# A change to a kernel

A Trainium2 kernel in raw Bass. Each change is traced through the code before it is run; then its result is given, and at the end why.

## The inputs

The reference program's inputs, by name, type and shape:

~~~text
L0_attn_x: float32 [2, 2048, 256]
L0_attn_Wq: float32 [256, 256]
L0_attn_Wk: float32 [256, 256]
L0_attn_Wv: float32 [256, 512]
L0_attn_Wg: float32 [256, 512]
L0_attn_Wgk1: float32 [256, 16]
L0_attn_Wgk2: float32 [16, 256]
L0_attn_bgk2: float32 [256]
L0_attn_Wo: float32 [512, 256]
L0_attn_g_norm_weight: float32 [128]
L0_ffn_Wr: float32 [256, 8]
L0_ffn_W1: float32 [8, 256, 384]
L0_ffn_W2: float32 [8, 384, 256]
L0_ffn_W3: float32 [8, 256, 384]
L1_attn_ln_gamma: float32 [256]
L1_attn_ln_beta: float32 [256]
L1_attn_W_in: float32 [256, 1024]
L1_attn_conv_w: float32 [512, 1, 4]
L1_attn_conv_b: float32 [512]
L1_attn_A_log: float32 [16]
L1_attn_B_mat: float32 [16, 512]
L1_attn_C_mat: float32 [512, 16]
L1_attn_D_vec: float32 [512]
L1_attn_Wd: float32 [512, 512]
L1_attn_bd: float32 [512]
L1_attn_W_out: float32 [512, 256]
L1_ffn_Wq: float32 [2048, 256]
L1_ffn_keys: float32 [8, 128, 2, 128]
L1_ffn_W_in: float32 [512, 256]
L1_ffn_W_out: float32 [256, 512]
L1_ffn_in_a: float32 [4096, 256]
L1_ffn_in_b: float32 [4096, 512]
L1_ffn_out_a: float32 [4096, 512]
L1_ffn_out_b: float32 [4096, 256]
L2_attn_W_ret: float32 [256, 256]
L2_attn_b_ret: float32 [256]
L2_attn_ln1_scale: float32 [256]
L2_attn_ln1_bias: float32 [256]
L2_attn_W1: float32 [256, 1024]
L2_attn_b1: float32 [1024]
L2_attn_W2: float32 [1024, 256]
L2_attn_b2: float32 [256]
L2_attn_ln2_scale: float32 [256]
L2_attn_ln2_bias: float32 [256]
L2_ffn_k0: bool [512, 1024]
L2_ffn_k1: bool [1024, 1024]
L2_ffn_k2: bool [1024, 256]
L2_ffn_s0: float32 []
L2_ffn_s1: float32 []
L2_ffn_s2: float32 []
L3_attn_q_proj_weight: float32 [256, 256]
L3_attn_k_proj_weight: float32 [256, 256]
L3_attn_v_proj_weight: float32 [256, 256]
L3_attn_o_proj_weight: float32 [256, 256]
L3_ffn_theta: float32 [256, 256]
L3_ffn_phi: float32 [256, 256]
L3_ffn_theta_noise: float32 [256, 256]
L3_ffn_phi_noise: float32 [256, 256]
~~~

## The kernel

This version passes the check below. Parts that the changes do not touch are left out, as marked.

~~~python
from contextlib import ExitStack
import concourse.bass as bass
from concourse import mybir
ALU = mybir.AluOpType
ACT = mybir.ActivationFunctionType
F32 = mybir.dt.float32
F32R = mybir.dt.float32r
BF16 = mybir.dt.bfloat16
U32 = mybir.dt.uint32
I32 = mybir.dt.int32
U8 = mybir.dt.uint8
AX = mybir.AxisListType
T = 4096
NB = 8
BW = 512
# ... lines 16 to 21 left out
        self.sem, self.by, self.n, self.at, self.known = sem, by, 0, {}, False
    def tick(self, *key):
        self.n += self.by
        self.at[key] = self.n
        return self.sem, self.by
    def has(self, *key):
        if not self.known or any(isinstance(k, int) and k < 0 for k in key):
            return self.sem, self.at.get(key, 0) if self.known else 0
        return self.sem, self.at[key]
# ... lines 31 to 33 left out
        return self.sem, max(self.at.values(), default=0)
# ... lines 35 to 39 left out
class Banks:
    def __init__(self, tiles):
        self.tiles, self.slot, self.before, self.empty = tiles, {}, {}, {}
# ... lines 43 to 45 left out
    def fill(self, *key, keep=False):
# ... lines 47 to 49 left out
        self.slot[key], self.before[key], self.last[i] = i, self.last[i], key
# ... lines 51 to 55 left out
    def freed(self, *key):
        return [s.has(*k) for s, k in self.empty.get(self.before[key], [])]
    def tile(self, *key):
        return self.tiles[self.slot.get(key, 0)]
    def emptied(self, step, *key):
        if (step, key) not in self.empty.setdefault(key, []):
            self.empty[key].append((step, key))
        return step.tick(*key)
class Mute:
    def then_inc(self, *_):
        return self
# ... lines 67 to 75 left out
    def wait_ge(self, sem, value):
        if self.eng is not None and value > self.seen.get(id(sem), 0):
            self.seen[id(sem)] = value
            self.eng.wait_ge(sem, value)
# ... lines 80 to 124 left out
def build(nc, d, out):
    ctx = ExitStack()
    with ctx:
# ... lines 128 to 140 left out
        def banks(tiles):
            rings.append(Banks(tiles))
# ... lines 143 to 145 left out
        PS = [PAIR[i // 2][:, i % 2, :] for i in range(8)]
# ... lines 147 to 182 left out
        def x_before(n):
            return latest.get(n, (XT.sem, 0))
# ... lines 185 to 209 left out
        def dve_norm(dve, S, ps, key, src, xa, xa_free, rs, scale_bias=None, dst=None, dst_free=()):
# ... lines 211 to 272 left out
        def layer0():
            TILES = 2 * T // 128 + 7
            NC = T // 128
            NXS, NGY = 6, 8
# ... lines 277 to 290 left out
            S_ = sb("S", [128, 2, 128])
# ... lines 292 to 330 left out
            xs = [part(i * 256, 256) for i in range(NXS)]
# ... lines 332 to 348 left out
            XSL, FWL = [load(f"xs{i}") for i in range(NXS)], [load(f"fw{i}") for i in range(4)]
# ... lines 350 to 526 left out
            def pe_moe(pe):
# ... lines 528 to 547 left out
                def columns(i):
# ... lines 549 to 551 left out
                    for k in range(2):
                        m = pe.transpose(p[:, k * 128:(k + 1) * 128], xs[i % NXS][:, k * 128:(k + 1) * 128], ident[:, :])
# ... lines 554 to 595 left out
            def dve_attn(dve):
# ... lines 597 to 623 left out
                def before(n, c):
# ... lines 625 to 670 left out
                def out_of(n):
                    for m in range(2):
                        dve.wait_ge(*AT.pe.has("wo", n, m))
                        dve.wait_ge(*x_before(n))
# ... lines 675 to 681 left out
                for n in range(NB + 1):
# ... lines 683 to 701 left out
                    before(n, 0)
# ... lines 703 to 709 left out
                    for c in range(4):
# ... lines 711 to 714 left out
                        if c < 3:
                            before(n, c + 1)
# ... lines 717 to 757 left out
            def dve_places(dve):
# ... lines 759 to 773 left out
                dve.tensor_reduce(tl[:, :, 0], pos[:, :, :], AX.X, ALU.add).then_inc(*FF.dve.tick("tl"))
# ... lines 775 to 791 left out
                for s in range(2):
                    i = dve.tensor_reduce(posf[:, s, :], oh[s][:, :, :].rearrange("p e c -> p c e"), AX.X, ALU.add)
# ... lines 794 to 796 left out
                dve.tensor_reduce(fe[:, :], fcmp[:, :, :], AX.X, ALU.add).then_inc(*FF.dve.tick("fe"))
# ... lines 798 to 810 left out
            def dve_moe(dve):
# ... lines 812 to 842 left out
                for c in range(0, NC, 2):
# ... lines 844 to 854 left out
                    dve.wait_ge(*x_before(c // 4))
# ... lines 856 to 1005 left out
            def pool_moe(pool):
# ... lines 1007 to 1011 left out
                def rows(i):
                    pool.wait_ge(*FF.pe.has("xT", i - NXS))
                    pool.indirect_dma_start(out=xs[i % NXS], out_offset=None, in_=XR,
# ... lines 1015 to 1076 left out
        def layer1():
# ... lines 1078 to 1081 left out
            Wi = sb("mWi", [128, 2, 1024])
            Wd = sb("mWd", [128, 4, 512])
            Wu = sb("mWo", [128, 4, 256])
            Bm = sb("mB", [128, 4, 16])
            Cm = sb("mC", [16, 512])
            Al = sb("mA", [16, 1])
            vec = sb("vec1", [128, 32])
            cw = sb("mcw", [128, 4, 4])
            Pi = sb("pWi", [128, 2, 512])
            Po = sb("pWo", [128, 4, 256])
            WS = sb("WS", [128, 2, 2048])
            xsb = sb("xsb", [128, 4, 3 + BW])
            u = sb("u", [128, 4, BW])
            bg = [sb(f"bg{i}", [128, 2, BW]) for i in range(2)]
            sA = sb("sA", [16, 1])
            o16 = sb("o16", [128, 16])
            tm = [sb(f"tm{i}", [128, BW]) for i in range(4)]
            dl = sb("dl", [16, BW])
            Bx = hs = sb("Bx", [16, BW])
            hl = sb("hl", [16, 1])
            mx = sb("mx", [128, 16, 8])
            mi = sb("mi", [128, 16, 8], U32)
            mif = sb("mif", [128, 16])
            idx = [sb(f"idx{i}", [128, 8], U32) for i in range(3)]
            gte = [sb(f"gte{i}", [128, 8]) for i in range(3)]
            gf = sb("gf", [128, 16])
            xt_ = sb("xt_", [128, 256])
            lin = sb("lin", [128, 16])
            hacc = sb("hacc", [128, 512])
            hg = sb("hg", [128, 512])
            dg = [sb(f"dg{i}", [128, 128])[:, :] for i in range(4)] + [hg[:, i * 128:(i + 1) * 128] for i in range(4)]
            hgT = sb("hgT", [128, 512])
            ph.close()
            gflat = GA[:, :, :].rearrange("p a b -> p (a b)")
            WqK = gflat[:, 0:4096].rearrange("p (a b) -> p a b", a=16)
            keys = gflat[:, 4096:6144].rearrange("p (a b) -> p a b", a=16)
            gam, bet, cvb, bd, Dv = vec[:, 0:2], vec[:, 2:4], vec[:, 4:8], vec[:, 8:12], vec[:, 12:16]
            NT = 32
            W1K, W1M, W1P = load("w1k"), load("w1m"), load("w1p")
            GAT = [[load(f"g{half}{h}") for h in range(8)] for half in range(2)]
            LN, SW, MA, PR = stage("ln1"), stage("keys"), stage("mamba"), stage("peer")
            psm, psk = banks(PS[0:3]), banks(PS[3:8])
            pe_all, dve_all, act_all = norm_all(LN, psm, [bg[0][:, :, :], bg[1][:, :, :], u[:, 0:2, :], u[:, 2:4, :]],
                                                lambda n: [], xn)
            names = ("ln1", "keys", "mamba", "peer")
            def x_ln(n):
                return LN.dve.has(n, "bc")
            def sp(sp):
                sp.dma_start(WqK, d["pWq"]).then_inc(*W1K.tick("pWq"))
                sp.dma_start(keys, d["keys"]).then_inc(*W1K.tick("keys"))
                for t_, n_ in ((Wi, "mWi"), (Wd, "mWd"), (Wu, "mWo"), (Bm, "mB"), (cw, "mcw")):
                    sp.dma_start(t_[:, :, :], d[n_]).then_inc(*W1M.tick(n_))
                for t_, n_ in ((Cm, "mC"), (Al, "mA"), (vec, "vec1")):
                    sp.dma_start(t_[:, :], d[n_]).then_inc(*W1M.tick(n_))
                for t_, n_ in ((Pi, "pWi"), (Po, "pWo")):
                    sp.dma_start(t_[:, :, :], d[n_]).then_inc(*W1P.tick(n_))
                layer_end(sp, *names)
            def pe_keys(pe):
                for _ in range(10):
                    yield
                pe.wait_ge(*W1K.total())
                for kk in range(2):
                    for g in range(4):
                        p = psk.fill("ws", kk, g)
                        pe.wait_all(psk.freed("ws", kk, g))
                        for i in range(4):
                            m = pe.matmul(p[:, i * 128:(i + 1) * 128], WqK[:, 4 * g + i, kk * 128:(kk + 1) * 128],
                                          keys[:, 4 * g + i, :], start=True, stop=True, skip_group_check=True)
                        m.then_inc(*SW.pe.tick("ws", kk, g))
                        yield
            def act_keys(act):
                for _ in range(10):
                    yield
                for kk in range(2):
                    for g in range(4):
                        act.wait_ge(*SW.pe.has("ws", kk, g))
                        act.activation(WS[:, kk, g * 512:(g + 1) * 512], psk.tile("ws", kk, g)[:, :], ACT.Copy).then_inc(
                            *psk.emptied(SW.act, "ws", kk, g))
                        yield
            def no_keys():
                for _ in range(18):
                    yield
            AT = dict(pn=(2, 4), px=(8, 8, 9, 10), pB=14, pd=(15, 16, 17, 18, 19, 20, 20), pg=(22, 24, 26, 28), pdl=21, pc=(25, 25, 26, 27),
                      dn=(3, 5), dh=8, dc=(9, 10, 11, 11), dp=(16, 17, 18, 19), db=23, ds=24, dy=(26, 27, 28, 29),
                      an=(3, 4), ax=(8, 9, 10, 11, 12, 13, 13), ae=(15, 16, 17, 18, 19), al=21, ag=(22, 24, 25, 26))
            SLOTS, RATIO, LATE = 32, 2.125, 1.0
            class Slots:
                def __init__(self):
                    self.now = 0
                def to(self, slot):
                    while self.now < slot:
                        self.now += 1
                        yield
            def pe_mamba(pe):
                pe.wait_ge(*W1M.total())
                def out_of(n):
                    for m in range(2):
                        p = psm.fill("mamba", n, m)
                        pe.wait_ge(*MA.dve.has("y", n, 3))
                        pe.wait_all(psm.freed("mamba", n, m))
                        chain(pe, p[:, :], [(Wu[:, k, m * 128:(m + 1) * 128], u[:, k, :]) for k in range(4)]).then_inc(
                            *MA.pe.tick("out", n, m))
                for n in range(NB):
                    hn, at = bg[0], Slots()
                    for slot, _ in enumerate(pe_norm(pe, MA, psm, ("n", n), both(xn, n), [x_ln(n)], bg[1], rstd[0])):
                        yield from at.to(AT["pn"][slot])
                        if n and slot == 0:
                            out_of(n - 1)
                    for i in range(4):
                        yield from at.to(AT["px"][i])
                        p = psm.fill("xs", n, i)
                        pe.wait_ge(*MA.dve.has("n", n, "out"))
                        pe.wait_all(psm.freed("xs", n, i))
                        chain(pe, p[:, :], [(Wi[:, k, i * 128:(i + 1) * 128], hn[:, k, :]) for k in range(2)]).then_inc(
                            *MA.pe.tick("xs", n, i))
                    yield from at.to(AT["pB"])
                    p = psm.fill("B", n)
                    pe.wait_ge(*MA.act.has("u", n, 3))
                    pe.wait_all(psm.freed("B", n))
                    chain(pe, p[0:16, :], [(Bm[:, k, :], u[:, k, :]) for k in range(4)]).then_inc(*MA.pe.tick("B", n))
                    for i in range(7):
                        yield from at.to(AT["pd"][i])
                        if i < 4:
                            p = psm.fill("d", n, i)
                            pe.wait_all(psm.freed("d", n, i))
                            chain(pe, p[:, :], [(Wd[:, k, i * 128:(i + 1) * 128], u[:, k, :]) for k in range(4)]).then_inc(
                                *MA.pe.tick("d", n, i))
                        if i == 2:
                            pd = psm.fill("delta", n, keep=True)
                            pe.wait_ge(*MA.dve.has("o16"))
                            pe.wait_all(psm.freed("delta", n))
                        if i > 1 and i != 4:
                            r = i - 2 if i < 4 else i - 3
                            pe.wait_ge(*MA.act.has("d", n, r))
                            chain(pe, pd[0:16, :], [(o16[:, :], tm[relu_slot[r]][:, :])], start=r == 0, stop=False).then_inc(
                                *MA.pe.tick("relu", n, r))
                    def gate(i):
                        p = psm.fill("gate", n, i)
                        pe.wait_all(psm.freed("gate", n, i))
                        chain(pe, p[:, :], [(Wi[:, k, 512 + i * 128:512 + (i + 1) * 128], hn[:, k, :])
                                            for k in range(2)]).then_inc(*MA.pe.tick("gate", n, i))
                    yield from at.to(AT["pg"][0])
                    gate(0)
                    yield from at.to(AT["pdl"])
                    pe.wait_ge(*MA.act.has("lnp", n))
                    chain(pe, pd[0:16, :], [(o16[:, :], tm[0][:, :])], start=False).then_inc(*MA.pe.tick("delta", n))
                    for i in range(1, 4):
                        yield from at.to(AT["pg"][i])
                        if i == 3:
                            psm.unkeep("delta", n)
                        gate(i)
                    for i in range(4):
                        yield from at.to(AT["pc"][i])
                        p = psm.fill("c", n, i)
                        pe.wait_ge(*MA.dve.has("scan", n))
                        pe.wait_all(psm.freed("c", n, i))
                        pe.matmul(p[:, :], Cm[:, i * 128:(i + 1) * 128], hs[:, :], start=True, stop=True).then_inc(
                            *MA.pe.tick("c", n, i))
                    yield from at.to(SLOTS)
                out_of(NB - 1)
            def pe_route(pe, t):
                ts = slice(t * 128, (t + 1) * 128)
                pe.wait_ge(*x_ln(t // 4))
                for g in range(4):
                    p = psk.fill("rt", t, g)
                    pe.wait_ge(*SW.act.has("ws", 1, g))
                    pe.wait_all(psk.freed("rt", t, g))
                    chain(pe, p[:, :], [(xn[:, k, ts], WS[:, k, g * 512:(g + 1) * 512]) for k in range(2)]).then_inc(
                        *PR.pe.tick("rt", t, g))
                    yield
            def pe_peer(pe):
                for t in range(2):
                    yield from pe_route(pe, t)
                def first_half(t):
                    ts = slice(t * 128, (t + 1) * 128)
                    p = psk.fill("xt", t)
                    pe.wait_all(psk.freed("xt", t))
                    for k in range(2):
                        m = pe.transpose(p[:, k * 128:(k + 1) * 128], xn[:, k, ts], ident[:, :])
                    m.then_inc(*PR.pe.tick("xt", t))
                    p = psk.fill("hid", t)
                    pe.wait_ge(*W1P.total())
                    pe.wait_all(psk.freed("hid", t))
                    chain(pe, p[:, :], [(xn[:, k, ts], Pi[:, k, :]) for k in range(2)]).then_inc(*PR.pe.tick("hid", t))
                def finish(t):
                    p = psk.fill("peer", t)
                    pe.wait_ge(*PR.act.has("hgT", t))
                    pe.wait_all(psk.freed("peer", t))
                    for m in range(2):
                        ms = slice(m * 128, (m + 1) * 128)
                        chain(pe, p[:, ms], [(Po[:, k, ms], hgT[:, k * 128:(k + 1) * 128]) for k in range(4)], stop=False)
                        for h in range(8):
                            pe.wait_ge(*PR.act.has("dg", t, h))
                            pe.matmul(p[:, ms], GB[:, h, 512 + m * 128:640 + m * 128], dg[h], start=False, stop=h == 7,
                                      skip_group_check=True).then_inc(*PR.pe.tick("oacc", t, m, h))
                first_half(0)
                for t in range(NT):
                    for _ in range(3):
                        yield
                    if t:
                        finish(t - 1)
                    for _ in range(4):
                        yield
                    for i, _ in enumerate(pe_route(pe, t + 2) if t + 2 < NT else iter(range(4))):
                        yield
                        if i == 1:
                            yield
                    p = psk.fill("hgT", t)
                    pe.wait_ge(*PR.act.has("hg", t))
                    pe.wait_all(psk.freed("hgT", t))
                    for k in range(4):
                        m = pe.transpose(p[:, k * 128:(k + 1) * 128], hg[:, k * 128:(k + 1) * 128], ident[:, :])
                    m.then_inc(*PR.pe.tick("hgT", t))
                    for _ in range(4):
                        yield
                    if t + 1 < NT:
                        first_half(t + 1)
                    yield
                finish(NT - 1)
            def pe(pe):
                pe_all(pe, pe_keys(pe))
                weave((pe_mamba(pe), RATIO, LATE), (pe_peer(pe), 1.0))
                layer_end(pe, *names)
            exp_slot, relu_slot, gate_slot = (0, 2, 1, 3), (1, 3, 2, 1), (2, 3, 1, 0)
            def dve_mamba(dve):
                def gated(n, i):
                    dve.wait_ge(*MA.pe.has("c", n, i))
                    dve.scalar_tensor_tensor(out=u[:, i, :], in0=u[:, i, :], scalar=Dv[:, i:i + 1],
                                             in1=psm.tile("c", n, i)[:, :], op0=ALU.mult, op1=ALU.add).then_inc(
                        *psm.emptied(MA.dve, "c", n, i))
                    dve.wait_ge(*MA.dve.has("c", n, i))
                    dve.wait_ge(*MA.act.has("gate", n, i))
                    dve.tensor_tensor(u[:, i, :], u[:, i, :], tm[gate_slot[i]][:, :], ALU.mult).then_inc(*MA.dve.tick("y", n, i))
                def out_of(n):
                    for m in range(2):
                        dve.wait_ge(*MA.pe.has("out", n, m))
                        dve.wait_ge(*x_before(n))
                        dve.tensor_tensor(blk(xT, m, n), blk(xT, m, n), psm.tile("mamba", n, m)[:, :], ALU.add).then_inc(
                            *x_add(psm, n, "mamba", n, m))
                        dve.wait_ge(*x_before(n))
                        dve.tensor_tensor(blk(xT, m, n), blk(xT, m, n), blk(xn, m, n), ALU.add).then_inc(
                            *x_add(None, n, "mamba", "residual", n, m))
                dve.wait_ge(*W1M.total())
                for n in range(NB):
                    at = Slots()
                    yield from at.to(1)
                    for slot, _ in enumerate(dve_norm(dve, MA, psm, ("n", n), both(xn, n), bg[0][:, :, :],
                                                      [x_ln(n), MA.pe.has("gate", n - 1, 3)], rstd[0], (gam, bet), bg[0])):
                        yield from at.to(AT["dn"][slot])
                        if n and slot == 0:
                            out_of(n - 1)
                    yield from at.to(AT["dh"])
                    dve.wait_ge(*MA.dve.has("conv", n - 1, 3))
                    if n % 4 == 0:
                        dve.memset(xsb[:, :, 0:3], 0.0).then_inc(*MA.dve.tick("halo", n))
                    else:
                        dve.tensor_copy(xsb[:, :, 0:3], xsb[:, :, BW:BW + 3]).then_inc(*MA.dve.tick("halo", n))
                    for i in range(4):
                        yield from at.to(AT["dc"][i])
                        dve.wait_ge(*MA.act.has("xs", n, i))
                        for k in range(3):
                            if k:
                                dve.wait_ge(*MA.dve.has(f"conv{k - 1}", n, i))
                            dve.scalar_tensor_tensor(out=tm[i][:, :], in0=xsb[:, i, k:k + BW], scalar=cw[:, i, k:k + 1],
                                                     in1=tm[i][:, :], op0=ALU.mult, op1=ALU.add).then_inc(
                                *MA.dve.tick(f"conv{k}" if k < 2 else "conv", n, i))
                    for i in range(1, 5):
                        yield from at.to(AT["dp"][i - 1])
                        if i == 1:
                            dve.wait_ge(*MA.act.has("exp", n, 0))
                            dve.tensor_scalar(tm[0][:, :], tm[0][:, :], 1.0, None, ALU.add).then_inc(*MA.dve.tick("prod", n, 0))
                        else:
                            dve.wait_ge(*MA.act.has("exp", n, i - 1))
                            dve.wait_ge(*MA.dve.has("prod", n, i - 2))
                            dve.scalar_tensor_tensor(out=tm[0][:, :], in0=tm[exp_slot[i - 1]][:, :], scalar=1.0, in1=tm[0][:, :],
                                                     op0=ALU.add, op1=ALU.mult).then_inc(*MA.dve.tick("prod", n, i - 1))
                    yield from at.to(AT["db"])
                    dve.wait_ge(*MA.dve.has("scan", n - 1))
                    dve.wait_ge(*MA.pe.has("delta", n))
                    dve.wait_ge(*MA.act.has("B", n))
                    dve.tensor_tensor(Bx[:, :], Bx[:, :], psm.tile("delta", n)[0:16, :], ALU.mult).then_inc(*MA.dve.tick("Bx", n))
                    yield from at.to(AT["ds"])
                    dve.wait_ge(*MA.dve.has("Bx", n))
                    dve.wait_ge(*MA.act.has("delta", n))
                    dve.wait_ge(*MA.dve.has("carry", n - 1))
                    dve.tensor_tensor_scan(hs[:, :], dl[:, :], Bx[:, :], 0.0 if n % 4 == 0 else hl[:, 0:1], ALU.mult,
                                           ALU.add).then_inc(*MA.dve.tick("scan", n))
                    dve.wait_ge(*MA.dve.has("scan", n))
                    dve.tensor_copy(hl[:, 0:1], hs[:, BW - 1:BW]).then_inc(*MA.dve.tick("carry", n))
                    for i in range(4):
                        yield from at.to(AT["dy"][i])
                        gated(n, i)
# ... lines 1374 to 1403 stand in the diff
                    yield from dve_route(dve, t)
                for t in range(NT):
                    ts = slice(t * 128, (t + 1) * 128)
                    gt_ = gte[t % 3]
                    def inner(h):
                        dve.wait_ge(*PR.act.has("xt", t))
                        dve.wait_ge(*GAT[0][h].has(t))
                        dve.wait_ge(*PR.dve.has("gt", t))
                        dve.wait_ge(*PR.dve.has("lin2", t - 1, 7))
                        dve.tensor_tensor_reduce(out=GA[:, h, 0:256], in0=xt_[:, :], in1=GA[:, h, 0:256],
                                                 scale=gt_[:, h:h + 1], scalar=0.0, op0=ALU.mult, op1=ALU.add,
                                                 accum_out=lin[:, h:h + 1]).then_inc(*PR.dve.tick("lin", t, h))
                    def outer(h):
                        dve.wait_ge(*PR.dve.has("lin", t, h))
                        if h:
                            dve.wait_ge(*PR.dve.has("hid", t) if h == 1 else PR.dve.has("hacc", t, h - 1))
                        else:
                            dve.wait_ge(*PR.pe.has("hid", t))
                        src = hacc[:, :] if h else psk.tile("hid", t)[:, :]
                        dve.scalar_tensor_tensor(out=hacc[:, :], in0=GA[:, h, 256:768], scalar=lin[:, h:h + 1], in1=src,
                                                 op0=ALU.mult, op1=ALU.add).then_inc(
                            *(PR.dve.tick("hacc", t, h) if h else psk.emptied(PR.dve, "hid", t)))
                    inner(0)
                    inner(1)
                    outer(0)
                    yield
                    inner(2)
                    outer(1)
                    inner(3)
                    yield
                    outer(2)
                    inner(4)
                    outer(3)
                    yield
                    inner(5)
                    outer(4)
                    yield
                    inner(6)
                    outer(5)
                    yield
                    inner(7)
                    outer(6)
                    outer(7)
                    yield
                    yield
                    for i, _ in enumerate(dve_route(dve, t + 2) if t + 2 < NT else iter(range(4))):
                        yield
                        if i == 1:
                            if t:
                                dve_finish(dve, t - 1)
                            yield
                    for h in range(8):
                        dve.wait_ge(*PR.act.has("hg", t))
                        dve.wait_ge(*GAT[1][h].has(t))
                        dve.wait_ge(*PR.act.has("dg", t - 1, 7))
                        dve.tensor_tensor_reduce(out=GB[:, h, 0:512], in0=hg[:, :], in1=GB[:, h, 0:512], scale=gt_[:, h:h + 1],
                                                 scalar=0.0, op0=ALU.mult, op1=ALU.add, accum_out=lin[:, 8 + h:9 + h]).then_inc(
                            *PR.dve.tick("lin2", t, h))
                        if h % 2:
                            yield
                    yield
                dve_finish(dve, NT - 1)
            def dve_finish(dve, t):
                ts = slice(t * 128, (t + 1) * 128)
                dve.wait_ge(*PR.pe.has("oacc", t, 1, 7))
                dve.wait_ge(*x_before(t // 4))
                dve.tensor_tensor(xT[:, :, ts], xT[:, :, ts], psk.tile("peer", t)[:, 0:256].rearrange("p (m t) -> p m t", m=2),
                                  ALU.add).then_inc(*x_add(psk, t // 4, "peer", t))
            def dve(dve):
                dve_all(dve, no_keys())
                dve.memset(o16[:, :], 1.0 / 512.0).then_inc(*MA.dve.tick("o16"))
                weave((dve_mamba(dve), RATIO, LATE), (dve_peer(dve), 1.0))
                layer_end(dve, *names)
            def act_mamba(act):
                for n in range(NB):
                    at = Slots()
                    yield from at.to(1)
                    for slot, _ in enumerate(act_norm(act, MA, psm, ("n", n), bg[0][:, :, :], bg[1][:, :, :],
                                                      [MA.pe.has("n", n - 1, "var")], rstd[0], [MA.pe.has("n", n - 1, "bc")])):
                        yield from at.to(AT["an"][slot])
                    for i in range(7):
                        yield from at.to(AT["ax"][i])
                        if i < 4:
                            act.wait_ge(*MA.dve.has("halo", n))
                            act.wait_ge(*MA.pe.has("xs", n, i))
                            act.wait_ge(*MA.dve.has("y", n - 1, gate_slot.index(i)))
                            act.activation(xsb[:, i, 3:3 + BW], psm.tile("xs", n, i)[:, :], ACT.Copy)
                            act.activation(tm[i][:, :], psm.tile("xs", n, i)[:, :], ACT.Identity, bias=cvb[:, i:i + 1],
                                           scale=cw[:, i, 3:4]).then_inc(*psm.emptied(MA.act, "xs", n, i))
                        if i > 2:
                            act.wait_ge(*MA.pe.has("out", n - 1, 1))
                            act.wait_ge(*MA.dve.has("conv", n, i - 3))
                            act.activation(u[:, i - 3, :], tm[i - 3][:, :], ACT.Silu).then_inc(*MA.act.tick("u", n, i - 3))
                    for i in range(5):
# ... lines 1498 to 1503 left out
                        if i < 4:
                            e1 = tm[exp_slot[i]]
# ... lines 1506 to 1515 left out
                        if i != 2:
                            if r > 1:
                                act.wait_ge(*MA.dve.has("prod", n, r - 1))
                            act.activation(tm[relu_slot[r]][:, :], psm.tile("d", n, r)[:, :], ACT.Relu, bias=bd[:, r:r + 1]).then_inc(
# ... lines 1520 to 1523 left out
                    act.activation(tm[0][:, :], tm[0][:, :], ACT.Ln).then_inc(*MA.act.tick("lnp", n))
                    for i in range(4):
# ... lines 1526 to 1535 left out
                        act.activation(tm[gate_slot[i]][:, :], psm.tile("gate", n, i)[:, :], ACT.Silu).then_inc(
                            *psm.emptied(MA.act, "gate", n, i))
                    yield from at.to(SLOTS)
            def act_peer(act):
                for _ in range(8):
                    yield
                def first_half(t):
                    act.wait_ge(*PR.dve.has("lin", t - 1, 7))
                    act.wait_ge(*PR.pe.has("xt", t))
                    act.activation(xt_[:, :], psk.tile("xt", t)[:, 0:256], ACT.Copy).then_inc(*psk.emptied(PR.act, "xt", t))
                def diagonals(t):
                    act.wait_ge(*PR.pe.has("hgT", t))
                    for h in range(8):
                        act.wait_ge(*PR.dve.has("lin2", t, h if h < 4 else 7))
# ... lines 1550 to 1552 left out
                for t in range(NT):
# ... lines 1554 to 1566 left out
                    act.activation(hgT[:, :], psk.tile("hgT", t)[:, :], ACT.Copy).then_inc(*psk.emptied(PR.act, "hgT", t))
# ... lines 1568 to 1581 left out
            def gather(pool, half, t, h):
                pool.indirect_dma_start(out=(GA, GB)[half][:, h, :], out_offset=None, in_=d[f"tab{half}"],
                                        in_offset=bass.IndirectOffsetOnAxis(ap=idx[t % 3][:, h:h + 1], axis=0),
                                        bounds_check=4095, oob_is_err=False).then_inc(*GAT[half][h].tick(t))
# ... lines 1586 to 1599 left out
        def layer2():
# ... lines 1601 to 1614 left out
            half = sb("half", [128, 1])
# ... lines 1616 to 1649 left out
                def to(self, slot):
                    while self.now < slot:
                        self.now += 1
                        yield
            def pe_mean(pe, S, key):
                p = psr.fill(*key, "mu")
                pe.wait_ge(*K.dve.has("ones"))
                pe.wait_ge(*S.dve.has(*key, "half"))
# ... lines 1658 to 1664 left out
            def dve_half(dve, S, key, src, ready, done):
                dve.wait_all(ready)
                dve.wait_all(done)
                dve.tensor_tensor(both_[:, :], src[:, 0, :], src[:, 1, :], ALU.add).then_inc(*S.dve.tick(*key, "half"))
# ... lines 1669 to 1815 left out
            def dve_reten(dve):
                def scan(n):
                    for m in range(2):
                        sig = e_[:, m, :]
                        dve.wait_ge(*RT.act.has("sig", n, m))
                        dve.wait_ge(*RT.dve.has("half"))
                        dve.wait_ge(*RT.dve.has("rl", n - 1, m))
                        dve.tensor_tensor_scan(sig, half[:, 0:1].broadcast_to([128, BW]), sig,
# ... lines 1824 to 1836 left out
                for n in range(NB):
# ... lines 1838 to 1885 left out
                    dve.wait_ge(*x_before(n))
# ... lines 1887 to 1900 left out
            def dve_binary(dve):
                for n in range(NB):
# ... lines 1903 to 1919 left out
                    for m in range(2):
                        dve.wait_ge(*x_before(n))
# ... lines 1922 to 1925 left out
            def dve(dve):
# ... lines 1927 to 1934 left out
                dve.memset(half[:, :], 0.5).then_inc(*RT.dve.tick("half"))
# ... lines 1936 to 2034 left out
        def layer3():
# ... lines 2036 to 2065 left out
            MX = [load(f"maxima{i}") for i in range(2)]
# ... lines 2067 to 2218 left out
            def pe_main(pe, j, n, tail, v):
# ... lines 2220 to 2245 left out
                before = None
                for kt in range(4 * n + 4):
                    off = max(0, (kt - 4 * n) * 128)
                    for pr in range(2):
# ... lines 2250 to 2260 left out
                        if pr == 1 and before is not None:
                            pv(n, *before)
# ... lines 2263 to 2265 left out
                    before = (kt, off)
                yield
                pv(n, *before)
# ... lines 2269 to 2327 left out
            def dve_phase(dve):
                for n in range(NB):
                    for m in range(2):
                        yield from nothing(3)
                        dve.wait_ge(*PH.act.has("sqrt", n, m))
                        dve.wait_ge(*x_before(n))
# ... lines 2334 to 2341 left out
            def dve_maxima(dve, j, n, pr):
                dve.wait_ge(*PP.dve.now())
                dve.wait_ge(*PP.pe.has("max", *divmod(4 * j + n - 2, 4)))
                dve.tensor_reduce(mz[n % 2][:, pr, :, :], pm[:, 2 * pr:2 * pr + 2, 4 * n:4 * n + 4, :], AX.X, ALU.max,
# ... lines 2346 to 2350 left out
            def dve_prep(dve, j, n):
                step = 0
                for pr in range(2):
                    for qt in range(4 * n, 4 * n + 4):
                        for c in range(n + 1):
# ... lines 2356 to 2358 left out
                            for hh in range(2):
                                dve.wait_ge(*PP.pe.has("s", j, pr, qt, c, hh))
                                p, m = psx.tile("s", j, pr, qt, c, hh)[:, 0:w], pm[:, 2 * pr + hh, qt, c:c + 1]
                                if c < n:
                                    v = dve.tensor_reduce(m, p, AX.X, ALU.max)
# ... lines 2364 to 2382 left out
            def dve_main(dve, j, n, tail, v):
                def finish(n):
                    b = j // 4
                    yield from nothing(5)
                    for m in range(2):
                        dve.wait_ge(*MN.pe.has("out", j, n, m))
                        dve.wait_ge(*x_before(4 * b + n))
# ... lines 2390 to 2593 left out
def layout(i):
# ... lines 2595 to 2603 left out
    def vec(width, *vs):
        cols, n = pv(*vs)
        cols.append(np.zeros((128, width - n), np.float32))
        return c(np.concatenate(cols, axis=1))
# ... lines 2608 to 2659 left out
~~~

## The check

Each version is built for the chip and then run in the instruction-level simulator with its race detector on. The run must end, and the outputs must be finite and agree with the reference within bounds. A version can fail by a data race, a semaphore race, a deadlock, NaN or inf, wrong values, a read of memory that it has not written, or a refusal by the build. The simulator fills memory that was never written with NaN and refuses most reads of bytes that still belong to an earlier tile.

## Change 1, to the kernel above

~~~diff
--- before.py
+++ after.py
@@ -1374,30 +1374,34 @@
                     yield from at.to(SLOTS)
                 out_of(NB - 1)
             def dve_route(dve, t):
-                for g in range(4):
-                    p = psk.tile("rt", t, g)
+                def maxima(g):
                     dve.wait_ge(*PR.dve.has("gt", t - 1))
                     dve.wait_ge(*PR.pe.has("rt", t, g))
                     dve.wait_ge(*PR.dve.has("mx0"))
-                    dve.tensor_reduce(mx[:, 4 * g:4 * g + 4, 0], p[:, :].rearrange("p (i k) -> p i k", i=4), AX.X, ALU.max).then_inc(
-                        *PR.dve.tick("mx", t, g))
+                    dve.tensor_reduce(mx[:, 4 * g:4 * g + 4, 0], psk.tile("rt", t, g)[:, :].rearrange("p (i k) -> p i k", i=4),
+                                      AX.X, ALU.max).then_inc(*PR.dve.tick("mx", t, g))
+                maxima(0)
+                for g in range(4):
+                    p = psk.tile("rt", t, g)
                     dve.wait_ge(*PR.dve.has("mx", t, g))
                     for i in range(4):
                         v = dve.max_index(mi[:, 4 * g + i, :], mx[:, 4 * g + i, :], p[:, i * 128:(i + 1) * 128])
+                        if g < 3 and i == 3:
+                            maxima(g + 1)
                     v.then_inc(*psk.emptied(PR.dve, "rt", t, g))
                     yield
                 dve.wait_ge(*PR.dve.has("idx", t - 1))
                 dve.wait_ge(*PR.dve.has("rt", t, 3))
                 dve.tensor_copy(mif[:, :], mi[:, :, 0]).then_inc(*PR.dve.tick("mif", t))
+                dve.wait_ge(*PR.dve.has("lin2", t - 3, 7))
+                dve.tensor_tensor(gte[t % 3][:, :], mx[:, 0:8, 0], mx[:, 8:16, 0], ALU.add).then_inc(*PR.dve.tick("gt0", t))
                 dve.wait_ge(*PR.dve.has("mif", t))
                 dve.scalar_tensor_tensor(out=gf[:, 0:8], in0=mif[:, 0:8], scalar=128.0, in1=mif[:, 8:16], op0=ALU.mult,
                                          op1=ALU.add).then_inc(*PR.dve.tick("gf", t))
+                dve.wait_ge(*PR.dve.has("gt0", t))
+                dve.tensor_scalar(gte[t % 3][:, :], gte[t % 3][:, :], 0.0, None, ALU.max).then_inc(*PR.dve.tick("gt", t))
                 dve.wait_ge(*PR.dve.has("gf", t))
                 dve.tensor_scalar(idx[t % 3][:, :], gf[:, 0:8], 4095.0, None, ALU.min).then_inc(*PR.dve.tick("idx", t))
-                dve.wait_ge(*PR.dve.has("lin2", t - 3, 7))
-                dve.tensor_tensor(gte[t % 3][:, :], mx[:, 0:8, 0], mx[:, 8:16, 0], ALU.add).then_inc(*PR.dve.tick("gt0", t))
-                dve.wait_ge(*PR.dve.has("gt0", t))
-                dve.tensor_scalar(gte[t % 3][:, :], gte[t % 3][:, :], 0.0, None, ALU.max).then_inc(*PR.dve.tick("gt", t))
             def dve_peer(dve):
                 dve.memset(mx[:, :, :], NEG).then_inc(*PR.dve.tick("mx0"))
                 for t in range(2):
~~~

### Trace

1. The diff, hunk by hunk:
   - The reduction moves into `maxima(g)`. It touches `mx[:, 4g:4g+4, 0]`, the `rt` bank in `psk`, and semaphore `PR.dve` under key `("mx", t, g)`.
   - `maxima(0)` is issued before the loop.
   - `maxima(g + 1)` is issued after the fourth `max_index` of group g, before `v.then_inc(*psk.emptied(PR.dve, "rt", t, g))`.
   - The `gt0` add moves up behind `mif`, with its `lin2` wait for t-3.
   - The `gt` max moves between `gf` and `idx`.

2. The moved tail first. Ticks now run `mif`, `gt0`, `gf`, `gt`, `idx`, and each instruction is issued where its tick is taken. `gt0` reads `mx` after `has("rt", t, 3)`, and writes `gte[t % 3]` after `has("lin2", t - 3, 7)`. `gt` waits on `gt0`, and `idx` waits on `gf`. All operands keep their shapes and stay in SBUF.

3. Does the earlier `gt` weaken the next route's protection of `mx` and `mi`? `maxima` waits on `has("gt", t - 1)`. That tick lies above `mif` and `gt0`, the readers of `mi` and `mx`, so both are complete before the next reduction or index write. `gf` is rewritten only after `has("idx", t - 1)`, which stands ahead of `mif`. This part holds.

4. Operands of `maxima`: the same `tensor_reduce` from one PSUM tile into the same strided `mx` columns, on VectorE. `PR.pe.has("rt", t, g)` travels with it, as do the `gt` and `mx0` waits. Bank and shape are unchanged.

5. Now the order of ticks against the order of issue. `tick` does `self.n += self.by` when the Python expression is evaluated. In trip g, `v` is the fourth `max_index`, already issued. Next `maxima(g + 1)` runs and takes its tick. Only afterwards is `psk.emptied(PR.dve, "rt", t, g)` evaluated, whose `step.tick(*key)` takes the following number. Both use `PR.dve`.

6. With N the count on entry, the recorded values are: mx0 = N+1; mx1 = N+2, rt0 = N+3; mx2 = N+4, rt1 = N+5; mx3 = N+6, rt2 = N+7; rt3 = N+8. The queue order of the incrementing instructions is reduce0, last index of group 0, reduce1, last index of group 1, reduce2, last index of group 2, reduce3, last index of group 3. The semaphore therefore reaches N+2 at the end of group 0's indexing, and N+3 only at the end of reduce1.

7. Does `dve.wait_ge(*PR.dve.has("mx", t, 1))` then cover reduce1? It waits for N+2, which group 0's last `max_index` supplies. Reduce1 may still be running. The next instruction in this generator is `max_index(mi[:, 4, :], mx[:, 4, :], ...)`, which reads the `mx` column that reduce1 writes. The middle trip repeats it: the wait for mx2 is N+4, given by group 1's last index, while reduce2 gives N+5. The last trip waits for N+6, while reduce3 gives N+7. Only group 0 is correctly covered.

8. Does queue order close it? The Trainium skill's VectorE page says the DRAIN between VectorE operations does not make a same-engine read-after-write safe without a semaphore. Work woven in at `yield` might add an ordering on some trips, but nothing printed ties every trip's reduction to such a wait. The read of `mx` is unordered.

9. Does the swapped number harm other waiters? PE's `freed` for rt0 waits N+3, one increment late, hence conservative. Reduce1, which supplies it, needs `rt(t, 1)` from PE. With five `psk` banks, the filler of rt0's bank comes after the other three `rt` fills, so no cycle forms. `has("rt", t, 3)` is N+8 and still means everything is complete.

10. Is it a semaphore race instead? The increments come from one engine in queue order, and `PR.dve` also has several outstanding at once in the tail (`mif` then `gt0`), so each value has a definite supplier. The wait is simply one count short, leaving two conflicting accesses to `mx`.

11. Weighing: the tail is sound, no deadlock appears, and banks are freed late rather than early. The short wait occurs for groups 1 to 3 of every route. The forecast is a report of a data race on `mx` between `tensor_reduce` and the following `max_index`; wrong indices would be a later consequence.

Verdict before the run: it fails with a data race (chance of passing: 4 in 100).

### Result

The version failed with a data race.

~~~text
RaceCondition: Single-core race (core 0)
READ(mx) without proper synchronization with prior op WRITE(mx) which is DVE instruction #1004, but this READ is only synchronized with DVE instructions through #1003.
Prior Instruction I-18134 : DVE TensorReduce wait:S[peer_pe]>=2 out=[dt.float32@mx_set+32:[[128, 128], [8, 4]]] in=[dt.float32@ps3_set+512:[[1024, 128], [128, 4], [1, 128]]] op=AluOpType.max axis=AxisListType.X  update:S[peer_dve]++1
Current Instruction I-18136 : DVE MaxIndex wait:S[peer_dve]>=3 out=[dt.uint32@mi_set+32:[[128, 128], [1, 8]]] in=[dt.float32@mx_set+32:[[128, 128], [1, 8]], dt.float32@ps3_set+512:[[1024, 128], [1, 128]]] 
~~~

## Trying a fix

Steps 5 to 7 found it. With N = 1 after `mx0`, I-18136 waits for `peer_dve` 3, `mx1`'s number, which group 0's last index supplies as #1003; reduction I-18134, #1004, supplies 4. The index increment must be attached before `maxima(g + 1)` takes its tick.

~~~diff
--- before.py
+++ after.py
@@ -1387,7 +1387,7 @@
                     for i in range(4):
                         v = dve.max_index(mi[:, 4 * g + i, :], mx[:, 4 * g + i, :], p[:, i * 128:(i + 1) * 128])
-                        if g < 3 and i == 3:
-                            maxima(g + 1)
                     v.then_inc(*psk.emptied(PR.dve, "rt", t, g))
+                    if g < 3:
+                        maxima(g + 1)
                     yield
                 dve.wait_ge(*PR.dve.has("idx", t - 1))
~~~

Ticks now follow issue order: mx0 N+1, rt0 N+2, mx1 N+3, up to rt3 N+8, so each index group waits for its own reduction, and PE's wait for a freed bank matches the last index. The instruction order and the total stay the same. The remaining risk is a deadlock, since `maxima(g + 1)` waits for PE one yield earlier than before the change; the printed slots mostly leave PE a slot of slack behind DVE, so a pass is likely. Chance of passing: 88 in 100.

The patched version passed the check.

The run confirms that, with ticks in queue order, the race is gone and no deadlock appears; the patched version was not run on a chip. It cures the fault and gives up nothing: each later reduction is still issued before the `yield`, and the reordered `gt0` and `gt` after the loop keep their new places. The forecast's slack of a slot between PE and DVE rests on the left-out `weave`, so it was a guess. No other printed place needs mending.

## Why change 1 failed

The rule that decides the case is in `self.n += self.by`: a number belongs to the Python call that takes it, while the semaphore counts increments in queue order. Before the change, the reduction's tick, its wait and its group's index tick stood in the order in which their instructions were issued.

A chip would likely be harmed (not run). The Trainium skill's VectorE page measures stale same-engine reads without a semaphore, cured also by one intervening DVE operation. No such operation is guaranteed here.

The trace in hindsight. The forecast before the first run was right, and steps 5 to 7 decided it; their recount through rt3 = N+8 holds. Step 9's bank order rests on the left-out body of `Banks.fill`, and step 8's remark on interleaved work on the left-out `weave`. The result settles step 10: the checker reported a data race on `mx`, not a semaphore race. The patched version keeps the reordered tail that steps 2 and 3 cleared, and it passes.

To carry over. When an instruction that ticks a semaphore is moved between another instruction and the later line that ticks that one's increment of the same semaphore, recount the tick order against the queue order: a wait on a recorded value may be met by the other instruction's increment.
